# Block 1 attention: the softmax denominator transposes, their PSUM home, and the semaphores around the value evacuation

A Trainium2 kernel in raw Bass, reviewed for correctness before it was run.

## The reference

~~~python
import numpy as np
import jax
import jax.numpy as jnp
def _softmax(x, axis=-1):
    return jax.nn.softmax(x, axis=axis)
def _gelu(x):
    return jax.nn.gelu(x, approximate=True)
def _silu(x):
    return jax.nn.silu(x)
def _sigmoid(x):
    return jax.nn.sigmoid(x)
def _layernorm(x, axis=-1, eps=1e-05):
    m = jnp.mean(x, axis=axis, keepdims=True)
    v = jnp.var(x, axis=axis, keepdims=True)
    return (x - m) / jnp.sqrt(v + eps)
def _scatter_add(tgt, idx, src, axis=0):
    return tgt.at[idx].add(src)
def _segment_sum(src, seg, n):
    return jax.ops.segment_sum(src, seg, n)
kernel_name = 'mk_prb_d2_jaxref_r8_2aea45'
def setup_inputs(seed: int=0):
    np.random.seed(seed)
    _w = jnp.asarray
    def _L0_attn_setup():
        import jax, jax.numpy as jnp
        import numpy as np
        D_MODEL = 256
        NUM_HEADS = 16
        D_HEAD = D_MODEL // NUM_HEADS
        SCALE = 1.0 / np.sqrt(D_HEAD)
        key = jax.random.key(seed)
        ks = jax.random.split(key, 5)
        B, S = (4, 256)
        qkv = jax.random.normal(ks[0], (B, S, D_MODEL), dtype=jnp.float32)
        in_proj = jax.random.normal(ks[1], (3 * D_MODEL, D_MODEL), dtype=jnp.float32) * (1.0 / np.sqrt(D_MODEL))
        in_proj_bias = jnp.zeros((3 * D_MODEL,), dtype=jnp.float32)
        out_w = jax.random.normal(ks[2], (D_MODEL, D_MODEL), dtype=jnp.float32) * (1.0 / np.sqrt(D_MODEL))
        out_b = jnp.zeros((D_MODEL,), dtype=jnp.float32)
        alibi_slopes = (2.0 ** (-jnp.linspace(1.0, 8.0, NUM_HEADS))).astype(jnp.float32)
        return {'qkv': qkv, 'in_proj': in_proj, 'in_proj_bias': in_proj_bias, 'out_w': out_w, 'out_b': out_b, 'alibi_slopes': alibi_slopes}
    _L0_attn_in = _L0_attn_setup()
    def _L0_ffn_setup():
        import jax, jax.numpy as jnp
        import numpy as np
        GOLDEN_CENTER = 1.0 / np.e
        GOLDEN_LOWER = 0.5 - np.log(4.0 / 3.0)
        GOLDEN_UPPER = 0.5
        def _golden_weights(x, Wr, temperature):
            inh = jax.nn.sigmoid(x @ Wr / temperature)
            in_zone = (inh >= GOLDEN_LOWER) & (inh <= GOLDEN_UPPER)
            distance = jnp.abs(inh - GOLDEN_CENTER)
            weights = jnp.exp(-distance / 0.1) * in_zone.astype(x.dtype)
            wsum = jnp.sum(weights, axis=-1, keepdims=True)
            no_expert = wsum < 1e-08
            fb = jnp.exp(-distance / 0.3)
            _, top2 = jax.lax.top_k(fb, 2)
            fb_mask = jnp.sum(jax.nn.one_hot(top2, weights.shape[-1], dtype=x.dtype), axis=-2)
            fb_w = fb * fb_mask
            fb_w = fb_w / jnp.maximum(jnp.sum(fb_w, axis=-1, keepdims=True), 1e-08)
            weights = jnp.where(no_expert, fb_w, weights)
            weights = weights / jnp.maximum(jnp.sum(weights, axis=-1, keepdims=True), 1e-08)
            return weights
        key = jax.random.key(seed)
        ks = jax.random.split(key, 5)
        B, T, D, E, F = (2, 256, 256, 8, 256)
        s_in = 1.0 / np.sqrt(D)
        s_f = 1.0 / np.sqrt(F)
        return {'x': jax.random.normal(ks[0], (B, T, D), dtype=jnp.float32), 'Wg': jax.random.normal(ks[1], (E, D, F), dtype=jnp.float32) * s_in, 'Wu': jax.random.normal(ks[2], (E, D, F), dtype=jnp.float32) * s_in, 'Wd': jax.random.normal(ks[3], (E, F, D), dtype=jnp.float32) * s_f, 'Wr': jax.random.normal(ks[4], (D, E), dtype=jnp.float32) * s_in, 'temperature': jnp.ones((1,), dtype=jnp.float32)}
    _L0_ffn_in = _L0_ffn_setup()
    def _L1_attn_setup():
        import jax, jax.numpy as jnp
        import numpy as np
        D_MODEL = 256
        N_HEADS = 16
        HEAD_DIM = D_MODEL // N_HEADS
        B, T = (2, 256)
        key = jax.random.key(seed)
        ks = jax.random.split(key, 9)
        s = 0.02
        x = jax.random.normal(ks[0], (B, T, D_MODEL), dtype=jnp.float32)
        Wq = jax.random.normal(ks[1], (N_HEADS, D_MODEL, HEAD_DIM), dtype=jnp.float32) * s
        bq = jax.random.normal(ks[2], (N_HEADS, HEAD_DIM), dtype=jnp.float32) * s
        Wk = jax.random.normal(ks[3], (N_HEADS, D_MODEL, HEAD_DIM), dtype=jnp.float32) * s
        bk = jax.random.normal(ks[4], (N_HEADS, HEAD_DIM), dtype=jnp.float32) * s
        Wv = jax.random.normal(ks[5], (N_HEADS, D_MODEL, HEAD_DIM), dtype=jnp.float32) * s
        bv = jax.random.normal(ks[6], (N_HEADS, HEAD_DIM), dtype=jnp.float32) * s
        Wo = jax.random.normal(ks[7], (D_MODEL, D_MODEL), dtype=jnp.float32) * s
        bo = jax.random.normal(ks[8], (D_MODEL,), dtype=jnp.float32) * s
        return {'x': x, 'Wq': Wq, 'bq': bq, 'Wk': Wk, 'bk': bk, 'Wv': Wv, 'bv': bv, 'Wo': Wo, 'bo': bo}
    _L1_attn_in = _L1_attn_setup()
    def _L1_ffn_setup():
        import jax, jax.numpy as jnp
        import numpy as np
        THRESHOLD = 0.05
        ACT_BITS = 4
        QMAX = 2 ** (ACT_BITS - 1) - 1
        EPS = 1e-08
        def ternarize(W, threshold):
            absW = jnp.abs(W)
            delta = threshold * jnp.max(absW)
            mask = absW > delta
            n = jnp.maximum(jnp.sum(mask), 1)
            alpha = jnp.sum(jnp.where(mask, absW, 0.0)) / n
            Wt = alpha * jnp.sign(W) * mask
            return W + jax.lax.stop_gradient(Wt - W)
        def ternary_linear(x, W, b, threshold=THRESHOLD):
            Wq = ternarize(W, threshold)
            return jnp.einsum('bsd,hd->bsh', x, Wq) + b
        def fp4_activation(x):
            scale = jnp.max(jnp.abs(x)) / QMAX + EPS
            q = jnp.clip(jnp.round(x / scale), -QMAX, QMAX) * scale
            return x + jax.lax.stop_gradient(q - x)
        key = jax.random.key(seed)
        k1, k2, k3, k4, k5 = jax.random.split(key, 5)
        B, S, D, H = (2, 512, 256, 1024)
        x = jax.random.normal(k1, (B, S, D), dtype=jnp.float32)
        W1 = jax.random.normal(k2, (H, D), dtype=jnp.float32) * (1.0 / np.sqrt(D))
        b1 = jax.random.normal(k3, (H,), dtype=jnp.float32) * 0.02
        W2 = jax.random.normal(k4, (D, H), dtype=jnp.float32) * (1.0 / np.sqrt(H))
        b2 = jax.random.normal(k5, (D,), dtype=jnp.float32) * 0.02
        return {'x': x, 'W1': W1, 'b1': b1, 'W2': W2, 'b2': b2}
    _L1_ffn_in = _L1_ffn_setup()
    _d = {'L0_attn_qkv': _L0_attn_in['qkv'], 'L0_attn_in_proj': _L0_attn_in['in_proj'], 'L0_attn_in_proj_bias': _L0_attn_in['in_proj_bias'], 'L0_attn_out_w': _L0_attn_in['out_w'], 'L0_attn_out_b': _L0_attn_in['out_b'], 'L0_attn_alibi_slopes': _L0_attn_in['alibi_slopes'], 'L0_ffn_Wg': _L0_ffn_in['Wg'], 'L0_ffn_Wu': _L0_ffn_in['Wu'], 'L0_ffn_Wd': _L0_ffn_in['Wd'], 'L0_ffn_Wr': _L0_ffn_in['Wr'], 'L0_ffn_temperature': _L0_ffn_in['temperature'], 'L1_attn_Wq': _L1_attn_in['Wq'], 'L1_attn_bq': _L1_attn_in['bq'], 'L1_attn_Wk': _L1_attn_in['Wk'], 'L1_attn_bk': _L1_attn_in['bk'], 'L1_attn_Wv': _L1_attn_in['Wv'], 'L1_attn_bv': _L1_attn_in['bv'], 'L1_attn_Wo': _L1_attn_in['Wo'], 'L1_attn_bo': _L1_attn_in['bo'], 'L1_ffn_W1': _L1_ffn_in['W1'], 'L1_ffn_b1': _L1_ffn_in['b1'], 'L1_ffn_W2': _L1_ffn_in['W2'], 'L1_ffn_b2': _L1_ffn_in['b2']}
    _x0 = _d['L0_attn_qkv']
    _d['L0_attn_qkv'] = jax.random.normal(jax.random.fold_in(jax.random.key(seed), 1), (8, 256, 256), dtype=_x0.dtype)
    del _x0
    return _d
def reference(L0_attn_qkv, L0_attn_in_proj, L0_attn_in_proj_bias, L0_attn_out_w, L0_attn_out_b, L0_attn_alibi_slopes, L0_ffn_Wg, L0_ffn_Wu, L0_ffn_Wd, L0_ffn_Wr, L0_ffn_temperature, L1_attn_Wq, L1_attn_bq, L1_attn_Wk, L1_attn_bk, L1_attn_Wv, L1_attn_bv, L1_attn_Wo, L1_attn_bo, L1_ffn_W1, L1_ffn_b1, L1_ffn_W2, L1_ffn_b2):
    def _L0_attn_ref(qkv, in_proj, in_proj_bias, out_w, out_b, alibi_slopes):
        import jax, jax.numpy as jnp
        import numpy as np
        D_MODEL = 256
        NUM_HEADS = 16
        D_HEAD = D_MODEL // NUM_HEADS
        SCALE = 1.0 / np.sqrt(D_HEAD)
        B, S, D = qkv.shape
        H, Dh = (NUM_HEADS, D_HEAD)
        proj = qkv @ in_proj.T + in_proj_bias
        q, k, v = jnp.split(proj, 3, axis=-1)
        q = q.reshape(B, S, H, Dh).transpose(0, 2, 1, 3)
        k = k.reshape(B, S, H, Dh).transpose(0, 2, 1, 3)
        v = v.reshape(B, S, H, Dh).transpose(0, 2, 1, 3)
        scores = jnp.einsum('bhqd,bhkd->bhqk', q, k) * SCALE
        pos = jnp.arange(S)
        rel = (pos[None, :] - pos[:, None]).astype(scores.dtype)
        scores = scores + rel[None, None] * alibi_slopes[None, :, None, None]
        causal_mask = pos[None, :] > pos[:, None]
        scores = jnp.where(causal_mask[None, None], -jnp.inf, scores)
        attn = jnp.maximum(jax.nn.softmax(scores, axis=-1), 1e-10)
        attended = jnp.einsum('bhqk,bhkd->bhqd', attn, v)
        attended = attended.transpose(0, 2, 1, 3).reshape(B, S, D)
        return attended @ out_w.T + out_b
    def _L0_ffn_ref(x, Wg, Wu, Wd, Wr, temperature):
        import jax, jax.numpy as jnp
        import numpy as np
        GOLDEN_CENTER = 1.0 / np.e
        GOLDEN_LOWER = 0.5 - np.log(4.0 / 3.0)
        GOLDEN_UPPER = 0.5
        def _golden_weights(x, Wr, temperature):
            inh = jax.nn.sigmoid(x @ Wr / temperature)
            in_zone = (inh >= GOLDEN_LOWER) & (inh <= GOLDEN_UPPER)
            distance = jnp.abs(inh - GOLDEN_CENTER)
            weights = jnp.exp(-distance / 0.1) * in_zone.astype(x.dtype)
            wsum = jnp.sum(weights, axis=-1, keepdims=True)
            no_expert = wsum < 1e-08
            fb = jnp.exp(-distance / 0.3)
            _, top2 = jax.lax.top_k(fb, 2)
            fb_mask = jnp.sum(jax.nn.one_hot(top2, weights.shape[-1], dtype=x.dtype), axis=-2)
            fb_w = fb * fb_mask
            fb_w = fb_w / jnp.maximum(jnp.sum(fb_w, axis=-1, keepdims=True), 1e-08)
            weights = jnp.where(no_expert, fb_w, weights)
            weights = weights / jnp.maximum(jnp.sum(weights, axis=-1, keepdims=True), 1e-08)
            return weights
        weights = _golden_weights(x, Wr, temperature)
        gate = jnp.einsum('btd,edf->betf', x, Wg)
        up = jnp.einsum('btd,edf->betf', x, Wu)
        h = jax.nn.silu(gate) * up
        e_out = jnp.einsum('betf,efd->betd', h, Wd)
        out = jnp.einsum('bte,betd->btd', weights, e_out)
        return out
    def _L1_attn_ref(x, Wq, bq, Wk, bk, Wv, bv, Wo, bo):
        import jax, jax.numpy as jnp
        import numpy as np
        D_MODEL = 256
        N_HEADS = 16
        HEAD_DIM = D_MODEL // N_HEADS
        B, T = (2, 256)
        Bn, Tn, C = x.shape
        H, _, D = Wq.shape
        scale = D ** (-0.5)
        q = jnp.einsum('btc,hcd->bhtd', x, Wq) + bq[None, :, None, :]
        k = jnp.einsum('btc,hcd->bhtd', x, Wk) + bk[None, :, None, :]
        v = jnp.einsum('btc,hcd->bhtd', x, Wv) + bv[None, :, None, :]
        scores = jnp.einsum('bhtd,bhsd->bhts', q, k) * scale
        neg = jnp.finfo(scores.dtype).min
        causal = jnp.triu(jnp.full((Tn, Tn), neg, dtype=scores.dtype), k=1)
        probs = jax.nn.softmax(scores + causal, axis=-1)
        y = jnp.einsum('bhts,bhsd->bhtd', probs, v)
        y = y.transpose(0, 2, 1, 3).reshape(Bn, Tn, H * D)
        return y @ Wo + bo
    def _L1_ffn_ref(x, W1, b1, W2, b2):
        import jax, jax.numpy as jnp
        import numpy as np
        THRESHOLD = 0.05
        ACT_BITS = 4
        QMAX = 2 ** (ACT_BITS - 1) - 1
        EPS = 1e-08
        def ternarize(W, threshold):
            absW = jnp.abs(W)
            delta = threshold * jnp.max(absW)
            mask = absW > delta
            n = jnp.maximum(jnp.sum(mask), 1)
            alpha = jnp.sum(jnp.where(mask, absW, 0.0)) / n
            Wt = alpha * jnp.sign(W) * mask
            return W + jax.lax.stop_gradient(Wt - W)
        def ternary_linear(x, W, b, threshold=THRESHOLD):
            Wq = ternarize(W, threshold)
            return jnp.einsum('bsd,hd->bsh', x, Wq) + b
        def fp4_activation(x):
            scale = jnp.max(jnp.abs(x)) / QMAX + EPS
            q = jnp.clip(jnp.round(x / scale), -QMAX, QMAX) * scale
            return x + jax.lax.stop_gradient(q - x)
        h = ternary_linear(x, W1, b1)
        h = jax.nn.gelu(h, approximate=False)
        y = ternary_linear(h, W2, b2)
        return fp4_activation(y)
    x = L0_attn_qkv
    xn = _layernorm(x, axis=-1)
    x = x + _L0_attn_ref(xn, L0_attn_in_proj, L0_attn_in_proj_bias, L0_attn_out_w, L0_attn_out_b, L0_attn_alibi_slopes) + _L0_ffn_ref(xn, L0_ffn_Wg, L0_ffn_Wu, L0_ffn_Wd, L0_ffn_Wr, L0_ffn_temperature)
    xn = _layernorm(x, axis=-1)
    x = x + _L1_attn_ref(xn, L1_attn_Wq, L1_attn_bq, L1_attn_Wk, L1_attn_bk, L1_attn_Wv, L1_attn_bv, L1_attn_Wo, L1_attn_bo) + _L1_ffn_ref(xn, L1_ffn_W1, L1_ffn_b1, L1_ffn_W2, L1_ffn_b2)
    return x
_drawn_inputs = setup_inputs
def setup_inputs(seed=0):
    import zlib
    import numpy as np
    out = dict(_drawn_inputs(seed))
    spreads = {'L0_attn_in_proj_bias': (0.0, 0.1), 'L0_attn_out_b': (0.0, 0.1)}
    factors = {'L1_attn_Wq': 8.0,
     'L1_attn_bq': 8.0,
     'L1_attn_Wk': 8.0,
     'L1_attn_bk': 8.0,
     'L1_attn_Wv': 3.0,
     'L1_attn_bv': 8.0,
     'L1_attn_Wo': 2.885,
     'L1_attn_bo': 3.712}
    for name, (base, spread) in spreads.items():
        noise = np.random.default_rng([zlib.crc32(name.encode()), seed]).standard_normal(out[name].shape)
        drawn = base * np.exp(spread * noise) if base else spread * noise
        out[name] = jnp.asarray(drawn.astype(out[name].dtype))
    for name, factor in factors.items():
        out[name] = (out[name] * factor).astype(out[name].dtype)
    return out
~~~

## The kernel before

This version failed with a data race:

~~~text
PsumBankConflict: PSUM bank conflict (core 0): PE WRITE(turn_ps) and the earlier Activation READ(turn_ps) both use PSUM bank 2, partitions 0-31, and nothing orders them: the earlier instruction is Activation instruction #243 and engine PE is only synchronized with Activation instructions through #240. Two engines may not access one 2048-byte PSUM bank within the same 32-partition quadrant at the same time, reads included and whether or not their bytes overlap (here partitions 0-127 on Activation and 0-127 on PE): the bank is one single-ported RAM per partition and the hardware does not arbitrate. On trn2 the NEFF runs to completion and NRT reports TRAINIUM_NC_ERROR_TYPE_PSUM_COLLISION (NRT_EXEC_COMPLETED_WITH_ERR, code 1004), a colliding read can return corrupted data and a colliding Activation or DVE write is mostly dropped; measured for every pairing of a PE write, an Activation read or write and a DVE read or write in one block, clean across quadrants and across banks. Order the two with a semaphore wait, or put them on different banks. (neuron-cc's scheduler fences such pairs, in a pass concourse does not run; Tile serializes the accesses to each PSUM bank.)
Prior Instruction I-1164 : ACT Activation wait:S[s_pv]>=R[Activation_tmp_774] out=[dt.float32@pt_set+128:[[3200, 128], [1, 384]]] in=[dt.float32@turn_ps_set:[[1024, 128], [1, 384]], 0, 1, 0] func=ActivationFunctionType.Copy  update:S[s_ev]++1
[cut]
~~~

Parts that the change does not touch are left out, as marked.

~~~python
from contextlib import ExitStack
import numpy as np
import concourse.bass as bass
from concourse import mybir
F32 = mybir.dt.float32
F16 = mybir.dt.float16
BF16 = mybir.dt.bfloat16
I32 = mybir.dt.int32
ALU = mybir.AluOpType
ACT = mybir.ActivationFunctionType
AX = mybir.AxisListType
R_MAX = bass.bass_isa.ReduceOp.max
R_ADD = bass.bass_isa.ReduceOp.add
P = 128
B, S, D = 8, 256, 256
H, C = 16, 16
NT = S // P
NK = D // P
E, F = 8, 256
NF = F // P
HID = 1024
NH = HID // P
PAD = 32
G4 = P // PAD
VB = P + C
SPLITS = 6
KR = SPLITS * C
EPS = 1e-5
CLAMP = 1e-10
MASKED = -1e30
BIG = 3e38
WSCALE = 16.0
GOLD_C = 1.0 / np.e
GOLD_LO = 0.5 - np.log(4.0 / 3.0)
GOLD_HI = 0.5
QMAX = 7.0
ROUND = 1.5 * 2.0 ** 23
BANKED = {"tr0", "q0", "k0", "v0", "gate", "up", "down", "op0",
          "tr1", "w1", "q1", "k1", "v1", "w2", "op1"}
RING = 3
NORM_LAG, TURN_LAG, VALUE_LAG = 1, 3, 1
PROBS = 8
TURNED = 8
LAG = {"scalar": {"score": 4, "m1": 1, "up": 4, "q0": 1, "turn": 1, "up:1": 5, "value:1": 0, "turn:4": 0},
# ... lines 45 to 47 left out
def with_heads(order, last):
    first = next(x for x in order if isinstance(x, int))
    out = []
    def head(s):
# ... lines 52 to 58 left out
        t -= VALUE_LAG
        if first <= t <= last and t % G4 == G4 - 1:
            out.append(("value", t // G4, 0))
    for item in order:
# ... lines 63 to 67 left out
FIRST_ORDER = """
# ... lines 69 to 75 left out
STEADY_ORDER = """
# ... lines 77 to 81 left out
LAST_ORDER = """
# ... lines 83 to 87 left out
FINAL_ORDER = """
# ... lines 89 to 101 left out
SPLIT = [("qk", 0), ("gu", 0), ("wd", 0), ("gu", 1), ("gu", 2), ("wd", 2), ("gu", 3), ("gu", 4), ("wd", 4), ("gu", 5),
# ... lines 103 to 105 left out
ORDERS = {"first": order_of(FIRST_ORDER, 31), "steady": order_of(STEADY_ORDER, 31),
          "last": order_of(LAST_ORDER, 31), "final": order_of(FINAL_ORDER, 15)}
USES_STEADY = uses(ORDERS["steady"])
assert USES_STEADY % RING == 0
ROUNDS = USES_STEADY // RING
STEADY = B - 2
USES_BEFORE = {"first": 0, "steady": uses(ORDERS["first"]), "last": uses(ORDERS["first"]) + USES_STEADY * STEADY}
USES_BEFORE["final"] = USES_BEFORE["last"] + uses(ORDERS["last"])
PASS_OF = {"first": 0, "steady": 1, "last": B - 1, "final": B}
TERN_STEPS = 6
ACC_STEPS = E + 1
# ... lines 117 to 164 left out
def heads_before(st, extra=0):
    return st.it.at(2 * H, st.arg - H + extra)
def sets_before(st, extra=0):
    return st.it.at(2 * H // G4, st.arg - H // G4 + extra)
def clamped_before(st, extra=0):
    return st.it.at(H, st.arg % H + extra)
def units_before(st, extra=0):
    return batch_of(st, 1).at(2, st.arg % H // 8 + extra)
def unit_of_set(st):
    return batch_of(st, 1).at(2, st.arg // 2 % NK + 1)
def at_before(st):
    return st.it.at(2 * NK, st.arg // 2 - NK)
def at_of_block(st, block):
    end = 2 * NK if (block == 1) != (st.kind in ("first", "final")) else NK
    return st.it.at(2 * NK, end - NK)
def ahead(n):
    return n.plus(1)
def wait(eng, sem, value):
    if not (isinstance(value, int) and value <= 0):
        eng.wait_ge(sem, value)
def settle(eng, passed):
    eng.sem_inc(passed, 1)
def run_passes(eng, do, before_block1, lag):
    for st in stages("first", Index(None, 0), lag):
        do(st)
    before_block1()
    with eng.Fori(0, STEADY) as j:
        for st in stages("steady", Index(j, 1), lag):
            do(st)
    for st in stages("last", Index(None, B - 1), lag):
        do(st)
    for st in stages("final", Index(None, B), lag):
        do(st)
def two_blocks(nc, x, wqk0, bqk0, wv0, vb0, wo0, ob0, slopes, wg, wu, wd, temp,
               wqk1, bqk1, wv1, vb1, wo1, ob1, w1t, b1c, w2t, b2, out):
    with ExitStack() as ctx:
        def sb(name, shape, dt=F32):
            return ctx.enter_context(nc.sbuf_tensor(name, shape, dt))
        def sem(name):
            return ctx.enter_context(nc.semaphore(name))
        score_ps = [ctx.enter_context(nc.psum_tensor(f"score_ps{i}", [P, 512], F32)) for i in range(2)]
        turns = ctx.enter_context(nc.psum_tensor("turn_ps", [P, 2, 512], F32))
        turn_ps = [turns[:, i] for i in range(2)]
        value_ps = ctx.enter_context(nc.psum_tensor("value_ps", [P, 512], F32))
        gen_ps = [ctx.enter_context(nc.psum_tensor(f"gen_ps{i}", [P, 512], F32)) for i in range(RING)]
        gu_hi = sb("gu_hi", [P, E, 2, NK, F], F16)
        gu_lo = sb("gu_lo", [P, E, 2, NK, F], F16)
        wd_hi = sb("wd_hi", [P, E, NF, D], F16)
        wd_lo = sb("wd_lo", [P, E, NF, D], F16)
        qk_hi = [sb(f"qk_hi{l}", [P, NK, 2 * D], F16) for l in range(2)]
        qk_lo = [sb(f"qk_lo{l}", [P, NK, 2 * D], F16) for l in range(2)]
        wv_sb = [sb("wv0_sb", [P, NK, D + E]), sb("wv1_sb", [P, NK, D])]
        wo_sb = [sb(f"wo{l}_sb", [P, NK, D]) for l in range(2)]
        t1_sb = sb("t1_sb", [P, NK, HID], F16)
        t2_sb = sb("t2_sb", [P, NH, D], F16)
        bqk = [sb(f"bqk{l}", [P, 4]) for l in range(2)]
        vb = [sb(f"vb{l}_sb", [P, D]) for l in range(2)]
        ob = [sb(f"ob{l}_sb", [P, D]) for l in range(2)]
        b2_sb = sb("b2_sb", [P, D])
        b1_sb = sb("b1_sb", [P, NH])
        slope_sb = sb("slope_sb", [P, H])
        half_t = sb("half_t", [P, 1])
        minus_half = sb("minus_half", [P, NT])
        before = sb("before", [P, E, E])
        ident = sb("ident", [P, P])
        bias0 = sb("bias0", [P, H, S])
        bias1 = sb("bias1", [P, S])
        x0 = sb("x0", [P, NT, D])
        acc = sb("acc", [P, NT, D])
        xb = [sb(f"xb{l}", [P, NT, D]) for l in range(2)]
        stats = sb("stats", [P, NT, 6])
        mv = [sb(f"mv{l}", [P, NT, 2]) for l in range(2)]
        var = [sb(f"var{l}", [P, NT]) for l in range(2)]
        rstd = [sb(f"rstd{l}", [P, NT]) for l in range(2)]
        xt = sb("xt", [P, NK, S])
        xt_hi = sb("xt_hi", [P, NK, S], F16)
        xt_lo = sb("xt_lo", [P, NK, S], F16)
        xe_hi = sb("xe_hi", [P, NK, S], F16)
        xe_lo = sb("xe_lo", [P, NK, S], F16)
        rest = sb("rest", [P, 2, 2, S])
        parts = sb("parts", [P, 2, 3, 2, S], BF16)
        q_stack = [sb(f"q_stack{i}", [KR, H // 2, S], BF16) for i in range(2)]
# ... lines 247 to 252 left out
        esum1 = sb("esum1", [P, 2, NT, H // 2])
        rsum1 = sb("rsum1", [P, NT, H // 2, C])
        rows1 = sb("rows1", [P, NT, P])
        pt = sb("pt", [P, 1 + 3 * TURNED, P])
        at = [sb(f"at{l}", [P, NK, S]) for l in range(2)]
# ... lines 258 to 296 left out
        scr = [[nc.dram_tensor(f"scr_{n}{l}", (SPLITS, C * H, S), BF16).ap() for n in "qk"] for l in range(2)]
        y_dram = nc.dram_tensor("y_dram", (B * NT, P, D), F32).ap()
        x2_dram = nc.dram_tensor("x2_dram", (B * NT, P, D), F32).ap()
# ... lines 300 to 322 left out
        s_v1z = sem("s_v1z")
        s_dve = sem("s_dve")
        s_gps = sem("s_gps")
        s_sp = sem("s_sp")
        full = [sem(f"full{i}") for i in range(RING)]
        s_st = [sem(f"s_st{l}") for l in range(2)]
        s_rstd = [sem(f"s_rstd{l}") for l in range(2)]
        s_xb = [sem(f"s_xb{l}") for l in range(2)]
        s_xn = [sem(f"s_xn{l}") for l in range(2)]
        s_xh = [sem(f"s_xh{l}") for l in range(2)]
        s_xl = [sem(f"s_xl{l}") for l in range(2)]
        s_ph = [sem(f"s_ph{l}") for l in range(2)]
        s_pr = [sem(f"s_pr{l}") for l in range(2)]
        s_pm = [sem(f"s_pm{l}") for l in range(2)]
        s_pl = [sem(f"s_pl{l}") for l in range(2)]
        s_v = [sem(f"s_v{l}") for l in range(2)]
        s_th = sem("s_th")
        s_rt = sem("s_rt")
        s_re = sem("s_re")
        s_w8 = sem("s_w8")
        s_xe = sem("s_xe")
        s_tg = sem("s_tg")
        s_ga = sem("s_ga")
        s_h0 = sem("s_h0")
        s_h0h = sem("s_h0h")
        s_h0l = sem("s_h0l")
        s_acc = sem("s_acc")
        s_h1 = sem("s_h1")
        s_h1h = sem("s_h1h")
        s_h1l = sem("s_h1l")
        s_y = sem("s_y")
        s_ym = sem("s_ym")
        s_x2 = sem("s_x2")
        s_sc = sem("s_sc")
        s_mx = sem("s_mx")
        s_ex = sem("s_ex")
        s_rz = sem("s_rz")
        s_nm = sem("s_nm")
        s_rr = sem("s_rr")
        s_rt1 = sem("s_rt1")
        s_rw = sem("s_rw")
        s_tn = sem("s_tn")
        s_ev = sem("s_ev")
        s_pv = sem("s_pv")
        s_at = sem("s_at")
        s_q = sem("s_q")
        s_qp = sem("s_qp")
        s_qa = sem("s_qa")
        s_qs = sem("s_qs")
        s_qo = sem("s_qo")
        RT = 25
        TERN = 10
        NC = 9
        POOL_IDENT, POOL_BEFORE, POOL_REL, POOL_PT = 2, 4, 7, 9
        SET_HALF, SET_BQ, SET_REL, SET_BIAS0 = 3, 5, 6, 6 + H
        def last_batch(n):
            return n.reg is None and n.off == B - 1
        def residual1(n):
            return xb[0] if last_batch(n) else xb[1]
        def split_parts(i):
            what, a = SPLIT[i]
            if what == "qk":
                return [w[a][:].rearrange("p k n -> p (k n)") for w in (qk_hi, qk_lo)]
            if what == "gu":
                return [w[:, a].rearrange("p m k f -> p (m k f)") for w in (gu_hi, gu_lo)]
            return [w[:, a:a + 2].rearrange("p e k d -> p (e k d)") for w in (wd_hi, wd_lo)]
        def read_by(st):
            n, a, l = st.n, st.arg, int(st.name[-1]) if st.name[-1] in "01" else None
            return {
                "tr": lambda: (s_xl[l], n.at(1, 1)),
                "q": lambda: (s_ph[l], n.at(6, 2)),
                "k": lambda: (s_ph[l], n.at(6, 5)),
                "v": lambda: (s_v[0], n.at(NT, a + 1)) if l == 0 else (s_v[1], ahead(n).at(NT, NT)),
                "gate": lambda: (s_ga, n.at(E, a + 1)),
                "up": lambda: (s_h0, n.at(E, a + 1)),
                "down": lambda: (s_acc, n.at(NT * ACC_STEPS, NT * st.place + NT)),
                "w1": lambda: (s_h1, n.at(NH, 2 * a + 2)),
                "w2": lambda: (s_y, ahead(n).at(NT, a + 1)),
                "op": lambda: (s_x2, ahead(n).at(NT, a + 1)) if l else (s_acc, n.at(NT * ACC_STEPS, NT * st.place + NT)),
            }[st.name if st.name in ("w1", "w2") else st.name.rstrip("01")]()
        block = ctx.enter_context(nc.Block())
        @block.sync
        def _(sp):
# ... lines 406 to 441 left out
            def do(st):
                n, name, it = st.n, st.name, st.it
                if name == "split" and st.arg + 2 < len(SPLIT):
                    load_raw(st.arg + 2)
                if name in ("l0", "l1"):
# ... lines 447 to 454 left out
                if name == "l0":
                    for u in (2, 3) if st.kind == "first" and n.off == 0 else (0, 1):
                        load_stack(0, n, n, u)
                if name == "fetch":
# ... lines 459 to 463 left out
                    sp.dma_start(x_all[:, 0:done, :], x2_tiles[:, 0:done, :]).then_inc(s_fin, 16)
                if name == "quant" and st.arg < B - 1:
                    t = NT * st.arg
                    sp.wait_ge(s_qo, st.arg + 1)
                    sp.dma_start(out_tiles[:, t:t + NT, :], y_all[:, t:t + NT, :]).then_inc(s_out, 16)
                if name == "w2" and st.arg == NT - 1 and st.kind != "final":
                    wait(sp, s_y, ahead(n).at(NT, NT))
                    if n.reg is not None:
                        settle(sp, s_sp)
                    sp.dma_start(y_tiles[:, bass.ds(n.at(NT), NT), :], y_sb).then_inc(s_yw, 16)
                if name == "op1" and st.arg == NT - 1:
                    wait(sp, s_x2, ahead(n).at(NT, NT))
                    if st.kind == "final":
# ... lines 477 to 484 left out
            for st in stages("first", Index(None, 0), {}):
                if st.name == "ln0a" and st.n.off == 1:
                    load_x(st.n)
                do(st)
# ... lines 489 to 505 left out
        def _(pool):
            pool.memset(ident[:], 0.0).then_inc(s_pool, 1)
            pool.wait_ge(s_pool, 1)
            pool.affine_select(out=ident[:], in_=ident[:], compare_op=ALU.not_equal, fill=1.0, base=0,
                               pattern=[[-1, P]], channel_multiplier=1).then_inc(s_pool, 1)
            pool.memset(before[:], 1.0).then_inc(s_pool, 1)
# ... lines 512 to 533 left out
            def do(st):
                n, name = st.n, st.name
                if name in ("ln0a", "ln1a"):
# ... lines 537 to 550 left out
                    pool.tensor_tensor(rstd[l][:], var[l][:], minus_half[:], ALU.pow).then_inc(s_rstd[l], 1)
                    if st.kind == "first" and n.off == 0:
                        load_weights()
                if name == "xe":
# ... lines 555 to 580 left out
                if name == "tern":
# ... lines 582 to 585 left out
                    if step == 4:
                        pool.wait_ge(s_t, TERN * i + 7)
                        pool.partition_all_reduce(t_tot[:, i], t_sum[:, i], P, R_ADD).then_inc(s_tp, 1)
                    if i == 1 and step == 5:
                        pool.wait_ge(s_lo, len(SPLIT))
                        pool.wait_ge(s_hi, len(SPLIT))
# ... lines 592 to 594 left out
        def _(act):
# ... lines 596 to 605 left out
            def do(st):
                n, name, b = st.n, st.name, st.bank
                g = gen_ps[b] if b is not None else None
                if name == "split":
                    i = st.arg
                    act.wait_ge(s_raw[i % 2], 16 * sum(2 if what == "gu" else 1 for what, _ in SPLIT[i % 2:i + 1:2]))
                    act.activation(split_parts(i)[0], raw[i % 2], ACT.Copy, scale=WSCALE).then_inc(s_hi, 1)
                if name in ("tr0", "tr1"):
                    l = int(name[2])
                    wait(act, full[b], st.filled)
                    wait(act, s_xe, n.at(2) if l == 0 else n.at(2, 2 if last_batch(n) else 4))
                    act.activation(xt[:].rearrange("p k s -> p (k s)"), g[:, :], ACT.Copy).then_inc(s_xh[l], 1)
                    act.activation(xt_hi[:].rearrange("p k s -> p (k s)"), g[:, :], ACT.Copy).then_inc(s_xh[l], 1)
                if name in ("q0", "k0", "q1", "k1"):
                    l, a = int(name[1]), "qk".index(name[0])
                    if n.reg is None and n.off == 0 and l == 0 and a == 0:
                        act.wait_ge(s_set, SET_BQ)
                    if a == 0:
# ... lines 624 to 634 left out
                    wait(act, s_ph[l], n.at(6, 3 * a + 2))
                    act.activation(parts[:, a, 0], rest[:, a], ACT.Copy).then_inc(s_ph[l], 1)
                if name in ("m0", "m1"):
                    l = int(name[1])
                    wait(act, s_pr[l], n.at(1, 1))
                    act.activation(parts[:, :, 1], rest[:], ACT.Copy).then_inc(s_pm[l], 1)
                if name == "v0":
                    t = st.arg
                    if t == 0 and n.reg is None and n.off == 0:
                        act.wait_ge(s_set, SET_HALF)
                    wait(act, full[b], st.filled)
# ... lines 646 to 654 left out
                    wait(act, s_ga, n.at(E, st.arg))
                    act.activation(tanh_sb[:], g[:, :], ACT.Tanh, scale=0.5 / WSCALE).then_inc(s_tg, 1)
                if name == "up":
                    wait(act, s_h0, n.at(E, st.arg + 1))
                    wait(act, s_acc, n.at(NT * ACC_STEPS, NT * st.place))
                    act.activation(h0_hi[:, st.arg % 2], hid0[:, st.arg % 2], ACT.Copy).then_inc(s_h0h, 1)
                if name == "w1":
                    if st.arg == 0:
                        wait(act, s_h1l, ahead(n).at(NH // 2))
                    wait(act, full[b], st.filled)
                    for j in range(2):
                        a = 2 * st.arg + j
                        act.activation(hid1[:, a], g[:, S * j:S * j + S], ACT.Gelu,
                                       bias=b1_sb[:, a:a + 1], scale=alpha[:, 0:1]).then_inc(s_h1, 1)
                if name == "h1":
                    a = 2 * st.arg
                    if a == 0:
                        wait(act, s_y, ahead(n).at(NT))
                    wait(act, s_h1, n.at(NH, a + 2))
                    act.activation(h1_parts[:, 0, a:a + 2], hid1[:, a:a + 2], ACT.Copy).then_inc(s_h1h, 1)
                if name == "score":
                    s = st.arg
                    k = s % PROBS
                    wait(act, s_mx, heads_before(st, 1))
                    for lo, hi, j in ((0, S, 0), (S, S + P, 1)):
                        row = 2 * (s % G4) + s // G4 % 2
                        total = esum[:, k, j:j + 1] if head_block(st) == 0 else \
                            esum1[:, s % H // 8, 1 - j, row:row + 1]
                        last = act.activation(probs[:, k, lo:hi], probs[:, k, lo:hi], ACT.Exp, scale=-1.0,
                                              bias=nmax[:, k, j:j + 1], accum_out=total)
                    last.then_inc(s_ex, 1)
                if name == "turn":
                    s = st.arg
                    wait(act, s_tn, heads_before(st, 1))
                    wait(act, s_pv, st.it.at(2 * H // G4, s // G4 - H // G4 - 1))
                    slot = 1 + 3 * (s % TURNED)
                    act.activation(pt[:, slot:slot + 3].rearrange("p t q -> p (t q)"), turn_ps[s % 2][:, 0:3 * P],
                                   ACT.Copy).then_inc(s_ev, 1)
                if name == "value" and st.arg % 2 == 1 and set_block(st) == 1:
                    wait(act, s_rt1, unit_of_set(st))
                    wait(act, s_at, at_before(st))
                    act.activation(rows1[:], turns[:, :, 3 * P:4 * P], ACT.Copy).then_inc(s_rw, 1)
                if name == "value" and st.arg % 2 == 1 and set_block(st) == 0:
                    g = st.arg // 2 % NK
                    wait(act, s_pv, sets_before(st, 1))
                    if g == 0:
                        wait(act, s_acc, st.it.at(NT * ACC_STEPS))
                    act.activation(at[0][:, g], value_ps[:, 0:S], ACT.Copy).then_inc(s_at, 1)
                if name == "quant":
                    if st.arg == 0:
                        act.wait_ge(s_q, 3)
                        act.wait_ge(s_fin, 32)
                    y = y_all[:, NT * st.arg:NT * st.arg + NT, :] if st.arg < B - 1 else y_sb
                    act.activation(y, y, ACT.Copy, scale=yred[:, 3:4], bias=ROUND).then_inc(s_qa, 1)
            def before_block1():
                act.wait_ge(s_t, 2 * TERN)
                act.wait_ge(s_v1z, 1)
            run_passes(act, do, before_block1, LAG["scalar"])
        @block.tensor
        def _(pe):
            def take(st):
                if st.before is not None:
                    wait(pe, *read_by(st.before))
                return gen_ps[st.bank]
            def do(st):
                n, name = st.n, st.name
                first = n.reg is None and n.off == 0
                if name in ("tr0", "tr1"):
                    l = int(name[2])
                    src = (x0, acc)[l]
                    if first and l == 0:
                        pe.wait_ge(s_pool, POOL_IDENT)
                    wait(pe, s_xn[l], n.at(NT, NT))
                    g = take(st)
                    for t in range(NT):
                        for k in range(NK):
                            last = pe.transpose(g[:, S * k + P * t:S * k + P * t + P], src[:, t, P * k:P * k + P], ident[:])
                    last.then_inc(full[st.bank], 1)
                if name in ("q0", "k0", "q1", "k1"):
                    l, a = int(name[1]), "qk".index(name[0])
                    if first and l == 0 and a == 0:
                        pe.wait_ge(s_lo, 1)
                    wait(pe, s_xl[l], n.at(1, 1))
# ... lines 738 to 745 left out
                if name in ("v0", "v1"):
                    l = int(name[1])
                    if first and l == 0 and st.arg == 0:
                        pe.wait_ge(s_wv0, 16)
                    wait(pe, s_xl[l], n.at(1, 1))
# ... lines 751 to 757 left out
                if name in ("gate", "up"):
                    m = ("gate", "up").index(name)
                    if st.arg == 0 and m == 0:
                        wait(pe, s_xe, n.at(2, 2))
                    if first and m == 0:
                        pe.wait_ge(s_lo, 1 + SPLIT.index(("gu", st.arg)))
                    g = take(st)
# ... lines 765 to 802 left out
                if name in ("op0", "op1"):
                    l = int(name[2])
                    if first and l == 0:
                        pe.wait_ge(s_wo, 16 * 4 * G4)
                    wait(pe, s_at, at_of_block(st, l))
                    g = take(st)
                    for t in (range(NT) if l == 0 else [st.arg]):
                        o = g[:, D * t:D * t + D] if l == 0 else g[:, 0:D]
                        for q in range(NK):
                            last = pe.matmul(o, at[l][:, q, P * t:P * t + P], wo_sb[l][:, q, :],
                                             start=(q == 0), stop=(q == NK - 1))
                    last.then_inc(full[st.bank], 1)
                if name == "score":
                    s = st.arg
                    u, hh = s // 8, s % 8
                    if hh == 0:
                        wait(pe, s_stack[u % 2], st.it.at(64, 32 * (u // 2)))
                    wait(pe, s_mx, heads_before(st, -1))
                    g, q, k = score_ps[s % 2], q_stack[u % 2], k_stack[u % 2]
                    pe.matmul(g[:, 0:S], q[:, hh, P:S], k[:, hh, :], start=True, stop=True)
                    pe.matmul(g[:, S:S + P], q[:, hh, 0:P], k[:, hh, 0:P], start=True, stop=True).then_inc(s_sc, 1)
                if name == "turn":
                    s = st.arg
                    wait(pe, *((s_nm, clamped_before(st, 1)) if head_block(st) == 0 else (s_ex, heads_before(st, 1))))
                    wait(pe, s_ev, heads_before(st, -1))
                    g, p = turn_ps[s % 2], probs[:, s % PROBS]
                    pe.transpose(g[:, 0:P], p[:, P:S], ident[:])
                    pe.transpose(g[:, P:2 * P], p[:, S:S + P], ident[:])
                    pe.transpose(g[:, 2 * P:3 * P], p[:, 0:P], ident[:]).then_inc(s_tn, 1)
                if name == "value":
                    l = set_block(st)
                    nb = batch_of(st, l)
                    b, r = st.arg % G4, st.arg % 2
                    if b == 0:
                        wait(pe, s_v[l], (nb if l == 0 else ahead(nb)).at(NT, NT))
                        if st.kind == "first":
                            pe.wait_ge(s_pool, POOL_PT)
                    wait(pe, s_ev, st.it.at(2 * H, G4 * (st.arg + 1) - H))
                    if r == 0:
                        wait(pe, s_at, at_before(st))
                    if l == 1 and r == 1:
                        wait(pe, s_rr, unit_of_set(st))
                        for t in range(NT):
                            last = pe.transpose(turn_ps[t][:, 3 * P:4 * P],
                                                rsum1[:, t].rearrange("p h c -> p (h c)"), ident[:])
                        last.then_inc(s_rt1, 1)
                    for t in range(NT):
                        for j in range(G4):
                            slot = 1 + 3 * ((G4 * st.arg + j) % TURNED)
                            first_col = VB * b + PAD * j - C * r
                            v = v_sb[l][:, t].rearrange("p b c -> p (b c)")[:, first_col:first_col + PAD]
                            lo, seen = (0, pt[:, slot + 1:slot + 3]) if t == 0 else \
                                (0, pt[:, 0:slot + 1:slot]) if l == 0 else (P, pt[:, slot])
                            last = pe.matmul(value_ps[PAD * j:PAD * j + PAD, lo:S], v, seen,
                                             start=(t == 0 and r == 0), stop=(t == 1 and r == 1))
                    last.then_inc(s_pv, 1)
            def before_block1():
                pe.wait_ge(s_lo, len(SPLIT))
                pe.wait_ge(s_t, 2 * TERN)
                pe.wait_ge(s_c, 16 * NC)
                pe.wait_ge(s_acc, NT * ACC_STEPS)
                pe.wait_ge(s_v[0], 2 * NT)
            run_passes(pe, do, before_block1, {})
        @block.vector
        def _(dve):
            def do(st):
                n, name, b = st.n, st.name, st.bank
                g = gen_ps[b] if b is not None else None
                if name == "setup" and st.arg == 0:
                    dve.memset(v_sb[0][:], 0.0).then_inc(s_set, 1)
                if name == "setup" and st.arg == 2:
                    dve.wait_ge(s_c, 16 * NC)
                    dve.reciprocal(half_t[:], half_t[:]).then_inc(s_set, 1)
                    dve.wait_ge(s_set, 2)
                    dve.tensor_scalar(half_t[:], half_t[:], 0.5, None, ALU.mult).then_inc(s_set, 1)
                    dve.tensor_scalar(bqk[0][:, 0:2], bqk[0][:, 0:2], float(C) ** -0.5, None, ALU.mult)\
                       .then_inc(s_set, 1)
                    dve.tensor_scalar(bqk[1][:, 0:2], bqk[1][:, 0:2], float(C) ** -0.5, None, ALU.mult)\
                       .then_inc(s_set, 1)
                if name == "setup" and st.arg == 1:
                    dve.wait_ge(s_pool, POOL_REL)
                    dve.tensor_copy(rel, rel_i).then_inc(s_set, 1)
                    dve.wait_ge(s_set, SET_REL)
                    for h in range(H):
                        dve.scalar_tensor_tensor(bias0[:, h], rel, slope_sb[:, h:h + 1], bias1[:], ALU.mult, ALU.add)\
                           .then_inc(s_set, 1)
                if name == "split":
                    i = st.arg
                    dve.wait_ge(s_hi, i + 1)
                    hi, lo = split_parts(i)
                    dve.scalar_tensor_tensor(lo, raw[i % 2], WSCALE, hi, ALU.mult, ALU.subtract).then_inc(s_lo, 1)
                if name == "tern":
                    i, step = st.arg // TERN_STEPS, st.arg % TERN_STEPS
                    t0 = TERN * i
                    w = (w1_raw, w2_raw)[i]
# ... lines 898 to 962 left out
                if name in ("v0", "v1"):
                    l = int(name[1])
                    for t in ([st.arg] if l == 0 else range(NT)):
# ... lines 966 to 969 left out
                        if t == 0:
                            if l == 0:
                                wait(dve, s_pv, n.at(8, -8) if n.reg is not None or n.off > 1 else 4 * n.off)
                            else:
                                wait(dve, s_pv, n.at(8, 4))
                        o = g[:, 0:D] if l == 0 else g[:, D * t:D * t + D]
                        four = dict(j=G4, c=C)
# ... lines 977 to 1080 left out
                    if t == 0:
                        wait(dve, s_xb[1], n.at(NT, NT))
                        wait(dve, s_x2w, ahead(n).at(16))
                    if st.kind == "final":
                        dve.wait_ge(s_qo, B)
                    rest_of_sum = y_sb if st.kind == "final" else residual1(n)
                    dve.tensor_tensor(x2_sb[:, t], g[:, 0:D], rest_of_sum[:, t], ALU.add).then_inc(s_x2, 1)
                if name == "score":
                    s, l = st.arg, head_block(st)
                    k, g = s % PROBS, score_ps[s % 2]
                    wait(dve, s_sc, heads_before(st, 1))
                    if st.kind == "steady":
                        settle(dve, s_dve)
                    if st.kind == "first":
                        dve.wait_ge(s_set, SET_BIAS0)
                    bias = bias0[:, s % H] if l == 0 else bias1[:]
                    for lo, hi, blo, j in ((0, S, 0, 0), (S, S + P, P, 1)):
                        last = dve.tensor_tensor_reduce(out=probs[:, k, lo:hi], in0=g[:, lo:hi], in1=bias[:, blo:S],
                                                        scale=-1.0, scalar=BIG, op0=ALU.add, op1=ALU.min,
                                                        accum_out=nmax[:, k, j:j + 1])
                    last.then_inc(s_mx, 1)
                if name == "norm" and head_block(st) == 0:
                    s = st.arg
                    k = s % PROBS
                    wait(dve, s_ex, heads_before(st, 1))
                    dve.reciprocal(rsum[:, k], esum[:, k]).then_inc(s_rz, 1)
                    wait(dve, s_rz, clamped_before(st, 1))
                    for lo, hi, j in ((0, S, 0), (S, S + P, 1)):
                        last = dve.tensor_scalar(probs[:, k, lo:hi], probs[:, k, lo:hi], rsum[:, k, j:j + 1], CLAMP,
                                                 ALU.mult, ALU.max)
                    last.then_inc(s_nm, 1)
                if name == "norm" and head_block(st) == 1 and st.arg % 8 == 7:
                    wait(dve, s_ex, heads_before(st, 1))
                    wait(dve, s_pv, st.it.at(2 * H // G4, (st.arg - 7) // G4 - H // G4))
                    dve.reciprocal(rsum1[:].rearrange("p t h c -> p (t h) c"),
                                   esum1[:, st.arg % H // 8].rearrange("p t h -> p (t h)").unsqueeze(2)
                                   .broadcast_to([P, NT * H // 2, C])).then_inc(s_rr, 1)
                if name == "value" and st.arg % 2 == 1 and set_block(st) == 1:
                    g = st.arg // 2 % NK
                    wait(dve, s_pv, sets_before(st, 1))
                    if g == 0:
                        wait(dve, s_x2, ahead(batch_of(st, 1)).at(NT))
                    wait(dve, s_rw, unit_of_set(st))
                    dve.tensor_tensor(at[1][:, g], value_ps[:, 0:S], rows1[:].rearrange("p t q -> p (t q)"), ALU.mult)\
                       .then_inc(s_at, 1)
                if name == "qmax":
                    dve.wait_ge(s_ym, B * NT)
                    dve.tensor_reduce(yred[:, 0:1], ymax[:], AX.X, ALU.max).then_inc(s_q, 1)
                    dve.wait_ge(s_qp, 1)
                    dve.tensor_scalar(yred[:, 2:3], yred[:, 1:2], 1.0 / QMAX, 1e-8, ALU.mult, ALU.add).then_inc(s_q, 1)
                    dve.wait_ge(s_q, 2)
                    dve.reciprocal(yred[:, 3:4], yred[:, 2:3]).then_inc(s_q, 1)
                if name == "quant":
                    c = st.arg
                    y = y_all[:, NT * c:NT * c + NT, :] if c < B - 1 else y_sb
                    dve.wait_ge(s_qa, c + 1)
                    dve.tensor_scalar(y, y, ROUND + QMAX, ROUND - QMAX, ALU.min, ALU.max).then_inc(s_q, 1)
                    dve.wait_ge(s_q, 4 + c)
                    dve.tensor_scalar(y, y, ROUND, yred[:, 2:3], ALU.subtract, ALU.mult).then_inc(s_qs, 1)
            def before_block1():
                dve.wait_ge(s_v1z, 1)
                for counts in (s_v[1], s_y, s_x2):
                    dve.sem_inc(counts, NT)
            run_passes(dve, do, before_block1, LAG["vector"])
def kernel(L0_attn_qkv, L0_attn_in_proj, L0_attn_in_proj_bias, L0_attn_out_w, L0_attn_out_b, L0_attn_alibi_slopes,
           L0_ffn_Wg, L0_ffn_Wu, L0_ffn_Wd, L0_ffn_Wr, L0_ffn_temperature, L1_attn_Wq, L1_attn_bq, L1_attn_Wk,
           L1_attn_bk, L1_attn_Wv, L1_attn_bv, L1_attn_Wo, L1_attn_bo, L1_ffn_W1, L1_ffn_b1, L1_ffn_W2, L1_ffn_b2):
    import concourse.bacc as bacc
    from concourse.bass_utils import run_bass_kernel_spmd
    def by_channel(w):
        w = w.reshape(-1, H, C).transpose(0, 2, 1)
        return w.reshape(-1, P, 2).transpose(0, 2, 1).reshape(-1, H * C)
    def columns(q, k):
        return np.concatenate([by_channel(q.reshape(1, -1)), by_channel(k.reshape(1, -1))], 1).reshape(4, P).T
    proj, pb = np.asarray(L0_attn_in_proj), np.asarray(L0_attn_in_proj_bias)
    a = {k: np.asarray(v) for k, v in locals().items() if k.startswith("L")}
    heads = {k: a["L1_attn_W" + k].transpose(1, 0, 2).reshape(D, D) for k in "qkv"}
    arrays = {
        "x": a["L0_attn_qkv"],
# ... lines 1160 to 1183 left out
    args = [nc.dram_tensor("in_" + k, v.shape, mybir.dt.from_np(v.dtype), kind="ExternalInput").ap() for k, v in arrays.items()]
    out = nc.dram_tensor("out_dram", (B, S, D), F32, kind="ExternalOutput").ap()
# ... lines 1186 to 1189 left out
~~~

## The change

In block 1 the softmax is normalised late: reciprocal row sums are spread over channels, transposed on the PE and multiplied into the value product. The change moves those transposes from the spare columns of the two turn banks to the unused upper half of `value_ps`, issued after the set's value matmuls, so the turn banks again serve only the turns. The value semaphore `s_pv` then covers both the product and the transposed rows. `s_rt1` goes away, and so do two waits that the new chain implies.

~~~diff
--- before.py
+++ after.py
@@ -202,10 +202,9 @@
             return ctx.enter_context(nc.sbuf_tensor(name, shape, dt))
         def sem(name):
             return ctx.enter_context(nc.semaphore(name))
         score_ps = [ctx.enter_context(nc.psum_tensor(f"score_ps{i}", [P, 512], F32)) for i in range(2)]
-        turns = ctx.enter_context(nc.psum_tensor("turn_ps", [P, 2, 512], F32))
-        turn_ps = [turns[:, i] for i in range(2)]
+        turn_ps = [ctx.enter_context(nc.psum_tensor(f"turn_ps{i}", [P, 512], F32)) for i in range(2)]
         value_ps = ctx.enter_context(nc.psum_tensor("value_ps", [P, 512], F32))
         gen_ps = [ctx.enter_context(nc.psum_tensor(f"gen_ps{i}", [P, 512], F32)) for i in range(RING)]
         gu_hi = sb("gu_hi", [P, E, 2, NK, F], F16)
         gu_lo = sb("gu_lo", [P, E, 2, NK, F], F16)
@@ -358,9 +357,8 @@
         s_ex = sem("s_ex")
         s_rz = sem("s_rz")
         s_nm = sem("s_nm")
         s_rr = sem("s_rr")
-        s_rt1 = sem("s_rt1")
         s_rw = sem("s_rw")
         s_tn = sem("s_tn")
         s_ev = sem("s_ev")
         s_pv = sem("s_pv")
@@ -690,11 +688,10 @@
                     slot = 1 + 3 * (s % TURNED)
                     act.activation(pt[:, slot:slot + 3].rearrange("p t q -> p (t q)"), turn_ps[s % 2][:, 0:3 * P],
                                    ACT.Copy).then_inc(s_ev, 1)
                 if name == "value" and st.arg % 2 == 1 and set_block(st) == 1:
-                    wait(act, s_rt1, unit_of_set(st))
-                    wait(act, s_at, at_before(st))
-                    act.activation(rows1[:], turns[:, :, 3 * P:4 * P], ACT.Copy).then_inc(s_rw, 1)
+                    wait(act, s_pv, sets_before(st, 1))
+                    act.activation(rows1[:].rearrange("p t q -> p (t q)"), value_ps[:, S:2 * S], ACT.Copy).then_inc(s_rw, 1)
                 if name == "value" and st.arg % 2 == 1 and set_block(st) == 0:
                     g = st.arg // 2 % NK
                     wait(act, s_pv, sets_before(st, 1))
                     if g == 0:
@@ -839,14 +836,8 @@
                             pe.wait_ge(s_pool, POOL_PT)
                     wait(pe, s_ev, st.it.at(2 * H, G4 * (st.arg + 1) - H))
                     if r == 0:
                         wait(pe, s_at, at_before(st))
-                    if l == 1 and r == 1:
-                        wait(pe, s_rr, unit_of_set(st))
-                        for t in range(NT):
-                            last = pe.transpose(turn_ps[t][:, 3 * P:4 * P],
-                                                rsum1[:, t].rearrange("p h c -> p (h c)"), ident[:])
-                        last.then_inc(s_rt1, 1)
                     for t in range(NT):
                         for j in range(G4):
                             slot = 1 + 3 * ((G4 * st.arg + j) % TURNED)
                             first_col = VB * b + PAD * j - C * r
@@ -854,8 +845,13 @@
                             lo, seen = (0, pt[:, slot + 1:slot + 3]) if t == 0 else \
                                 (0, pt[:, 0:slot + 1:slot]) if l == 0 else (P, pt[:, slot])
                             last = pe.matmul(value_ps[PAD * j:PAD * j + PAD, lo:S], v, seen,
                                              start=(t == 0 and r == 0), stop=(t == 1 and r == 1))
+                    if l == 1 and r == 1:
+                        wait(pe, s_rr, unit_of_set(st))
+                        for t in range(NT):
+                            last = pe.transpose(value_ps[:, S + P * t:S + P * t + P],
+                                                rsum1[:, t].rearrange("p h c -> p (h c)"), ident[:])
                     last.then_inc(s_pv, 1)
             def before_block1():
                 pe.wait_ge(s_lo, len(SPLIT))
                 pe.wait_ge(s_t, 2 * TERN)
@@ -1116,9 +1112,8 @@
                                    esum1[:, st.arg % H // 8].rearrange("p t h -> p (t h)").unsqueeze(2)
                                    .broadcast_to([P, NT * H // 2, C])).then_inc(s_rr, 1)
                 if name == "value" and st.arg % 2 == 1 and set_block(st) == 1:
                     g = st.arg // 2 % NK
-                    wait(dve, s_pv, sets_before(st, 1))
                     if g == 0:
                         wait(dve, s_x2, ahead(batch_of(st, 1)).at(NT))
                     wait(dve, s_rw, unit_of_set(st))
                     dve.tensor_tensor(at[1][:, g], value_ps[:, 0:S], rows1[:].rearrange("p t q -> p (t q)"), ALU.mult)\
~~~

## The check

The check is the build for the chip, then a run in the instruction-level simulator with its race detector on. The run must end, and the outputs must be finite and agree with the reference within bounds. The ways it can end:

A. it passes
B. a data race: two accesses to the same memory (SBUF, PSUM or DRAM) that nothing orders, a PSUM bank conflict among them
C. a semaphore race: a wait that different increments can meet, or an increment or clear that is not ordered with a wait and can change what the wait sees
D. deadlock or hang: instructions wait on each other for ever, whether the build finds the cycle, the simulator stops, or the run times out
E. NaN or inf turns up in an output or on the way
F. wrong values: finite, but they differ from the reference by more than the check allows
G. a read of memory that was never written or still holds another tile's data, or an access out of bounds
H. the build refuses the kernel: no space, an operand or instruction that the hardware rules do not allow, or a check of the builder such as low-precision accumulation
I. the chip stops the program with an error

## The review, before the run

The reported conflict came from writing `turn_ps[t][:, 3 * P:4 * P]` while Activation still read that bank for a later turn. Those writes are gone. Each turn bank is now written only by `turn` on PE, behind `wait(pe, s_ev, heads_before(st, -1))`, and read only by `turn` on Activation. PSUM still totals 2+2+1+3 = 8 banks, and indexing plain `turn_ps{i}` tensors matches how `score_ps` is used.

**`value_ps` bank, the riskiest place.** In block 1 it now has four kinds of access: PE matmuls to 0:256, PE transposes to 256:512, an Activation read of 256:512, and a DVE read of 0:256. Disjoint columns do not help, because the Trainium skill's "PSUM — Partial Sum Buffer" makes bank and quadrant the unit of collision, reads included.
- PE to Activation: `last.then_inc(s_pv, 1)` now sits on the second transpose. Activation waits `sets_before(st, 1)`, which for set 5 of pass `it` is 8·it+2. The count before the pass is 8·it−4 and sets 0 to 5 add 6, so it matches.
- Activation to DVE: DVE waits `s_rw` at `unit_of_set(st)`. The removed DVE wait on `s_pv` is implied through Activation.
- DVE to PE: set 6 has r == 0 and waits `s_at` at 4·it+1, which is DVE's increment for set 5. That increment follows `s_rw`, so the Activation read is covered too. The next pass's set 0 waits 4·it+2. The final pass's set 0 waits 30 = 2+4·7.
- Set 4 waits 4·it, which covers both block 0 evacuations. Nobody reads the bank between r == 0 and r == 1.

**Accumulation bits.** A starting transpose clears the written bits over the whole bank. By then all matmuls of both sets of the pair are issued, so no partial sum is left to lose. The data stays readable, as the same PSUM page says. `score` already starts two groups in one bank and reads both. The next set's r == 0 matmul starts each quadrant afresh.

**`rows1`.** Activation dropped `wait(act, s_at, at_before(st))`. The rewrite for set 7 waits for set 7's `s_pv`. PE reaches that only after set 6 waited for DVE's `s_at` of set 5, which is the read of `rows1`. It is ordered transitively.

**`rsum1`.** DVE rewrites it for head 31 after `s_pv` reaches 8·it+2. Set 5's transposes now end exactly at that increment. Head 23 waits 8·it, and head 7 of the final pass waits 60 = 4+56. All cover the previous reader.

**`s_at` has two producers.** Activation increments it for block 0 and DVE for block 1. PE waits for the previous pair before each new pair, and DVE's increment follows Activation's through `s_rw`. The increments cannot swap.

**Deadlock.** PE waits for `s_rr` later than before, never earlier. `s_rr` for head 23 needs earlier sets and exponentials, not set 5's own `s_pv`. Activation used to block at the same stage on `s_rt1`, which already stood behind PE's `s_ev`, `s_at` and `s_rr` waits. No new cycle appears.

**Layout.** The `esum1` row is 2·(s%4)+(s//4%2), and a head's value rows start at 32j+16r, so they agree. `1 - j` maps the first score slice (queries 128..255) to t = 1. Transposes go to S+P·t, so flattening `rows1` gives query order 0..255. The last transpose ends at 512. All 256 columns are written before Activation reads them.

**Operands and numerics.** DVE takes one PSUM input and one SBUF input. Everything here is fp32, each row sum is at least 1, and block 1 attention does not feed the quantised branch.

**Least trust.** The `value_ps` hand-over PE, Activation, DVE, PE rests wholly on transitive ordering. The earlier run stopped around the first block 1 transpose, so the later block 1 steps have no run behind them here. The lag tables and stage orders are also partly hidden, as is any other use of `turns` or `s_rt1`.

Chances: A 0.77, B 0.08, C 0.02, D 0.04, E 0.01, F 0.04, G 0.01, H 0.02, I 0.01.

Forecast: A

## The result

The version passed the check. It also gave the right result on a Trainium2 chip.

## Why

**The old conflict.** The tool message pairs a PE write with an Activation read of `turn_ps`, offset 0, whose result goes to `pt_set+128`. That read is a turn evacuation into slot 1, so its head has `s % TURNED == 0`.

PE's own turns cannot be the writer. `wait(pe, s_ev, heads_before(st, -1))` covers the previous head in the same bank. The other writer was the denominator transpose into `turn_ps[t][:, 3 * P:4 * P]`. Before it, PE had waited for `s_ev` only through the set's own heads. For set 5 that is 32·it+8, which covers heads 16 to 23. Head 24 has slot 1 and bank 0, so it fits as the open read. The change removes this write, and the run with the race detector no longer fails.

**The new bank, `value_ps`.** The transposes now share a bank with the product, so every hand-over of that bank must be ordered:
- PE to Activation: `last.then_inc(s_pv, 1)` follows the `if`, so in an odd block 1 set it sits on the second transpose. Activation waits `sets_before(st, 1)`, which for set 5 is 8·it+2. Left on the last matmul, the increment would have let Activation read while the transposes wrote (not run).
- Activation to DVE: `wait(dve, s_rw, unit_of_set(st))` keeps the two reads apart. Disjoint columns would not. The Trainium skill, in "PSUM — Partial Sum Buffer", says two engines on one bank and quadrant collide, reads included. Waiting on `s_pv` alone would have left those reads unordered (not run).
- DVE to PE: `wait(pe, s_at, at_before(st))` at the next even set. Set 6 needs 4·it+1, and set 0 of the next pass needs 4·it+2. Both are DVE's increments, which come after `s_rw`.

**The order of matmuls and transposes.** The transposes moved from before the odd set's matmuls to after them. This matters because a write that starts a group clears the written bits of the whole bank in the quadrants it writes, though not the data. If the transposes start groups, leaving them in the old position with the new destination would have cleared the bits over the even set's partial sums. The odd set's matmuls carry `start=(t == 0 and r == 0)`, which is false there, so those with `t == 0` would have overwritten instead of added (not run). In the shipped order no later matmul of the pair needs the bits. The even set's starts also left the upper half clear in all four quadrants, so by the written bits alone the transposes overwrite there with or without a start flag.

**The dropped waits.** Activation's `wait(act, s_at, at_before(st))` protected `rows1`. Now set 7's `s_pv` comes only after PE's set 6 waited for DVE's `s_at` of set 5, which ends that read. DVE's `s_pv` wait is implied through `s_rw`. For `rsum1`, DVE's rewrite at head 31 waits for `s_pv` at 8·it+2, which now falls on set 5's second transpose.

**Progress.** PE's `s_rr` wait moved later. The reciprocal behind it needs `s_ex` and, for head 23, `s_pv` at 8·it. Neither depends on the set that waits.

**Not settled.** No run left out one of these parts, so the pass supports them together and not one by one. The flag that `pe.transpose` uses is not visible in the call. The helper `batch_of` and the code behind `.at` are left out, and the lag tables and the stage orders are partly left out, so the counts read `.at(a, b)` as `a` times the index plus `b`.

## On a chip

The race detector judges whether something orders two accesses ("nothing orders them" in the earlier message), not by the chip's own timing. On the chip the hardware does not arbitrate two engines on one PSUM bank, and near the edge of the overlap reads can be spoiled without an error being raised; this rests on the Trainium skill's "PSUM — Partial Sum Buffer". Here the version also gave the right result on a Trainium2 chip, though no number of chip runs is shown.

## The review in hindsight

The forecast was right. The deciding step was to treat `value_ps` as one bank and not as two column ranges: "Disjoint columns do not help". From there the review closed each hand-over with a wait: 8·it+2 for Activation, `s_rw` for DVE, 4·it+1 and 4·it+2 for PE's return. It also saw that the dropped `s_at` wait is replaced by PE's set 6 wait, and that `s_rr` gains no new cycle.

One step is looser than it reads. "A starting transpose clears the written bits over the whole bank" covers the case that `pe.transpose` starts a group, and the call shows no flag. The conclusion about the bits does not need it: the even set's `start` matmuls cover all four quadrants and leave the upper columns clear, so by the written bits alone the transposes overwrite either way. Saying so would have closed the point about the bits whatever the flag.

## What to carry to other kernels

When a result moves into the spare columns of another PSUM bank, order every pair of engines that share a quadrant of that bank, two readers included, because columns do not separate them. Check also where the new write falls in the bank's accumulation: a write that starts a group must not fall between the first and the last matmul of another group open in the same quadrants of that bank, and a matmul or fp32 transpose that does not start one adds wherever the bits are still set. When waits are dropped as implied, follow the chain through each engine with counts, and check that the increment sits on the last write to that bank before the read, on a later compute instruction of that engine, or on or behind a drain or wait of that engine that covers the write, even where the reader does not need that write's data.
